# A change to a kernel

A Trainium2 kernel in raw Bass. Each change is traced through the code before it is run; then its result is given, and at the end why.

## The inputs

From the reference program:

~~~python
kernel_name = 'mk_adaln_ffn_d1_seqx_r4_35b4e8'
~~~

The reference program's inputs, by name, type and shape:

~~~text
x: float32 [128, 64, 1024]
cond_128: float32 [128, 128]
L0_cond_W0: float32 [128, 128]
L0_cond_b0: float32 [128]
L0_cond_W1: float32 [128, 128]
L0_cond_b1: float32 [128]
L0_cond_W2: float32 [128, 8]
L0_cond_b2: float32 [8]
L0_cond_weight: float32 [8, 64, 64, 1]
L0_cond_bias_k: float32 [8, 64]
L0_ffn_W_base: float32 [1024, 1024]
L0_ffn_b_base: float32 [1024]
L0_ffn_W_router: float32 [8, 1024]
L0_ffn_A: float32 [8, 16, 1024]
L0_ffn_B: float32 [8, 1024, 16]
~~~

## The kernel

This version passes the check below. Parts that the changes do not touch are left out, as marked.

~~~python
from contextlib import ExitStack
import numpy as np
import concourse.bass as bass
from concourse import mybir
ALU = mybir.AluOpType
ACT = mybir.ActivationFunctionType
F32 = mybir.dt.float32
F32R = mybir.dt.float32r
U32 = mybir.dt.uint32
AX_X = mybir.AxisListType.X
P = 128
BATCH, CH, D = 128, 64, 1024
HID = 128
KERNELS = 8
EXPERTS, RANK = 8, 16
ER = EXPERTS * RANK
PAIR = P // CH
TILES = BATCH // PAIR
UNITS = TILES // 2
BANK = 512
AR = ER + EXPERTS
WIDE = AR + D
HALF = WIDE // 2
PART = HALF // 2
CHUNKS = 4
XBLOCK = CHUNKS * P
WBLOCK = CHUNKS * HALF
CUTS = (0, 384, 772, WIDE)
PIECES = 3
LORA_SCALE = 2.0
ROUTE_STEPS = 9
B11, B21, T1, B22, T2, T4, T3 = range(7)
B12 = T4
PRODUCTS, FIRST_PRODUCTS, FIRST_SPLITS = 7, 8, 4
AT = {"A11": 1, "A12": 2, "S2": 3, "S1": 4, "S3": 5, "S4": 6, "A22": 7}
FIRST_PRODUCT = {("A11", B11): 1, ("A21", B11): 2, ("A12", B21): 3, ("A22", B21): 4, ("A11", B12): 5,
                 ("A21", B12): 6, ("A12", B22): 7, ("A22", B22): 8}
FIRST_SPLIT = {"A11": 1, "A21": 2, "A12": 3, "A22": 4}
FIRST_SLOT = {"A11": 0, "A12": 1, "A21": 2, "A22": 3}
WEIGHT = {"A11": B11, "A12": B21, "S2": T2, "S1": T1, "S3": T3, "S4": B22, "A22": T4}
SLOT = {"A11": 0, "A12": 1, "S2": 2, "S1": 3, "S3": 0, "S4": 1, "A22": 2}
SLOTS = 4
RAW = {"A11": 0, "A12": 1, "A21": 2, "A22": 3, "S2": 0, "S4": 1, "S3": 2}
SUM_AT = {"S1": 1, "S3": 2, "S2": 3, "S4": 4}
SMALL = {}
# ... lines 46 to 50 left out
SMALL_COLS = _at
KEEP_COLS = P + 2 * EXPERTS
GROUPS, GROUP_ROWS = 4, 32
GROUP_COLS = CH * CH // GROUPS
MIX_COLS = GROUP_COLS + P
O_BANK, T_BANK = 4, 7
def accumulators(u):
    return (0, 2) if u % 2 == 0 else (2, 0)
def out_columns(piece):
    first = max(CUTS[piece], AR)
    return slice(first - AR, CUTS[piece + 1] - AR), slice(first - CUTS[piece], CUTS[piece + 1] - CUTS[piece])
def build(nc, x, xT, small, keep, mix_w, wide, b_base, bT, out):
# ... lines 63 to 66 left out
    agg_w_dram = nc.dram_tensor("agg_w_rows", (BATCH * CH, CH), F32, kind="Internal").ap()
    agg_w_pairs = agg_w_dram.rearrange("(t p) o -> t p o", p=P)
    with ExitStack() as ctx:
        def sb(name, shape, dt=F32):
            return ctx.enter_context(nc.sbuf_tensor(name, shape, dt))
        def sem(name):
            return ctx.enter_context(nc.semaphore(name))
# ... lines 74 to 78 left out
        ones_r = sb("ones_r", [P, P], F32R)
# ... lines 80 to 100 left out
        with ExitStack() as start_ctx:
            def start_sb(name, shape, dt=F32):
                return start_ctx.enter_context(nc.sbuf_tensor(name, shape, dt))
# ... lines 104 to 107 left out
            small_sb = start_sb("small_sb", [P, SMALL_COLS])
            ones = start_sb("ones", [P, P])
# ... lines 110 to 121 left out
        b_hi = sb("b_hi", [P, D], F32R)
        b_lo = sb("b_lo", [P, D], F32R)
# ... lines 124 to 130 left out
        ps = ctx.enter_context(nc.psum_tensor("ps", [P, 8, BANK], F32))
        hwT = ps[:, T_BANK, 0:P]
        small_in = sem("small_in")
        keep_in = sem("keep_in")
        mix_w_in = sem("mix_w_in")
        b11_in = [sem("b11_in0"), sem("b11_in1")]
        b12_in = sem("b12_in")
        b21_in = sem("b21_in")
        b22_in = sem("b22_in")
        bT_in = sem("bT_in")
        bias_out_in = sem("bias_out_in")
        zeroed = sem("zeroed")
        ones_done = sem("ones_done")
# ... lines 144 to 155 left out
        w_lo_done = sem("w_lo_done")
        t_made = sem("t_made")
        b_hi_done = sem("b_hi_done")
        b_lo_done = sem("b_lo_done")
# ... lines 160 to 162 left out
        first_xT_in = [sem("first_xT_in0"), sem("first_xT_in1")]
# ... lines 164 to 168 left out
        x_lo_done = sem("x_lo_done")
# ... lines 170 to 172 left out
        product_mm = sem("product_mm")
# ... lines 174 to 176 left out
        z11_summed = sem("z11_summed")
# ... lines 178 to 197 left out
        SPLIT_AT = {"B11": 2, "B21": 3, "B12": 4, "T1": 5, "B22": 6, "T2": 7, "T3": 8, "T4": 9}
        B11_CHUNKS = [slice(0, 2), slice(2, 4)]
        T_AT = {"T1": 1, "T2": 2, "T4": 3, "T3": 4}
        def weight_parts(w):
            return (t3_hi, t3_lo) if w == T3 else (w_hi[:, w, :, :], w_lo[:, w, :, :])
        def chunked(stage):
            return stage.rearrange("p (j n) -> p j n", n=HALF)
        b11_stage = t_stage = chunked(w_stage[:, 0, :])
        b2_stage = t4_stage = chunked(w_stage[:, 1, :])
        b12_stage = chunked(b12_sb[:])
        b22_stage = chunked(b22_sb[:])
        bT_stage = x_sb[:, 1, :]
        def tile_no(u, side):
            return u * 2 + side
        def products(u, name):
            return u * PRODUCTS + (FIRST_PRODUCTS - PRODUCTS + AT[name])
        def splits(u, name):
            return u * PRODUCTS + (FIRST_SPLITS - PRODUCTS + AT[name])
        def sums(u, name):
            return u * 4 + (SUM_AT[name] - 4)
        def raw(name):
            return s1_sb[:] if name == "S1" else xT_sb[:, RAW[name], :]
        def halves(z):
            return z[:, 0:HALF].rearrange("p (k n) -> p k n", k=2), z[:, HALF:WIDE].rearrange("p (k n) -> p k n", k=2)
        z_hi_left, z_hi_right = halves(z_hi)
        z_lo_left, z_lo_right = halves(z_lo)
        def acc(first):
            return ps[:, first:first + 2, 0:PART]
        def columns(k):
            return slice(CUTS[k], CUTS[k + 1])
        def width(k):
            return CUTS[k + 1] - CUTS[k]
        def units(eng, unit):
            for u in (1, 2):
                unit(u, u, False, u == 1)
            with eng.Fori(0, (UNITS - 4) // 2) as turn:
                for i in range(2):
                    unit(turn * 2 + (3 + i), 1 + i, False)
            unit(UNITS - 1, 1, True)
        LAST = UNITS - 1
        block = ctx.enter_context(nc.Block())
        @block.sync
        def _(sp):
            def load_mix(u, side):
                pair = agg_w_pairs[tile_no(u, side)]
                for par in range(PAIR):
                    blk = slice(par * CH, (par + 1) * CH)
                    sp.dma_start(mix[blk, side, blk], pair[blk, :]).then_inc(mix_in[side], 16)
            def load_first_mix(side):
                for par in range(PAIR):
                    b, blk = side * PAIR + par, slice(par * CH, (par + 1) * CH)
                    sp.dma_start(mix[blk, side, blk], agg_w[b:b + 1, :].rearrange("b (i o) -> b i o", i=CH)
                                 ).then_inc(mix_in[side], 16)
            def load_xT(u):
                sp.dma_start(xT_sb[:].rearrange("p b n -> p (b n)"), xT_units[u]).then_inc(xT_in, 16)
            def store(u, side):
                sp.wait_ge(out_done, tile_no(u, side) + 1)
                sp.dma_start(out_tiles[tile_no(u, side)], x_sb[:, side, :]).then_inc(stored[side], 16)
            sp.dma_start(small_sb[:], small).then_inc(small_in, 16)
            sp.dma_start(xT_sb[:, 0, :], xT_units[0][:, 0:XBLOCK]).then_inc(first_xT_in[0], 16)
            for h, js in enumerate(B11_CHUNKS):
                cols = slice(js.start * HALF, js.stop * HALF)
                sp.dma_start(w_stage[:, 0, cols], wide_blocks[0][:, cols]).then_inc(b11_in[h], 16)
            sp.dma_start(keep_sb[:], keep).then_inc(keep_in, 16)
            sp.dma_start(xT_sb[:, 1:4, :].rearrange("p b n -> p (b n)"), xT_units[0][:, XBLOCK:]
                         ).then_inc(first_xT_in[1], 16)
            sp.dma_start(w_stage[:, 1, :], wide_blocks[2]).then_inc(b21_in, 16)
            for r in range(GROUPS):
                rows = slice(r * GROUP_ROWS, r * GROUP_ROWS + KERNELS)
                sp.dma_start(mix_w_sb[rows, :], mix_w[r * KERNELS:(r + 1) * KERNELS, :]).then_inc(mix_w_in, 16)
            sp.dma_start(b12_sb[:], wide_blocks[1]).then_inc(b12_in, 16)
            sp.dma_start(b22_sb[:], wide_blocks[3]).then_inc(b22_in, 16)
            sp.wait_ge(x_lo_done, FIRST_SPLITS)
            load_xT(1)
            sp.wait_ge(zeroed, 2)
            for n in range(2):
                sp.wait_ge(agg_done[n], 4)
            load_first_mix(0)
            load_first_mix(1)
            sp.dma_start(agg_w_dram.rearrange("(b i) o -> b (i o)", b=BATCH), agg_w[:]).then_inc(agg_w_out, 16)
            sp.dma_start(bias_out[:], b_base.partition_broadcast(P)).then_inc(bias_out_in, 16)
            for side in range(2):
                sp.wait_ge(mix_in[side], 16 * PAIR)
            sp.wait_ge(agg_w_out, 16)
            sp.dma_start(bT_stage, bT).then_inc(bT_in, 16)
            sp.wait_ge(mix_lo_done, 2)
            load_mix(1, 0)
            load_mix(1, 1)
            def unit(u, par, last, first=False):
                store(u - 1, 0)
                if not last:
                    sp.wait_ge(mix_lo_done, tile_no(u, 0) + 1)
                    load_mix(u + 1, 0)
                    sp.wait_ge(x_lo_done, splits(u, "A22"))
                    load_xT(u + 1)
                store(u - 1, 1)
                if not last:
                    sp.wait_ge(mix_lo_done, tile_no(u, 1) + 1)
                    load_mix(u + 1, 1)
            units(sp, unit)
            for side in range(2):
                store(LAST, side)
            for side in range(2):
                sp.wait_ge(stored[side], UNITS * 16)
        @block.tensor
        def _(pe):
            def block_part(bank, s, w, part, start, chunks=slice(0, CHUNKS)):
                dst, cols = ps[:, bank + part, 0:PART], slice(part * PART, (part + 1) * PART)
                high, low = weight_parts(w)
                for c in range(chunks.start, chunks.stop):
                    rows, last = slice(c * P, (c + 1) * P), c == CHUNKS - 1
                    first = start and c == 0
                    nc.tensor.matmul(dst, x_hi[:, s, rows], high[:, c, cols], start=first, stop=False,
                                     skip_group_check=True)
                    nc.tensor.matmul(dst, x_hi[:, s, rows], low[:, c, cols], start=False, stop=False,
                                     skip_group_check=True)
                    mm = nc.tensor.matmul(dst, x_lo[:, s, rows], high[:, c, cols], start=False, stop=last,
                                          skip_group_check=True)
                return mm
            def first_product(bank, name, w, start):
                for part in range(2):
                    mm = block_part(bank, FIRST_SLOT[name], w, part, start)
                mm.then_inc(product_mm, 1)
            def product_part(bank, name, part, start):
                return block_part(bank, SLOT[name], WEIGHT[name], part, start)
            def product(bank, name, start):
                for part in range(2):
                    mm = product_part(bank, name, part, start)
                mm.then_inc(product_mm, 1)
            def column_sums(bank, w, start=False, stop=False):
                high, low = weight_parts(w)
                for part in range(2):
                    dst, cols = ps[:, bank + part, 0:PART], slice(part * PART, (part + 1) * PART)
                    for c in range(CHUNKS):
                        nc.tensor.matmul(dst, ones_r[:], high[:, c, cols], start=start and c == 0, stop=False)
                        mm = nc.tensor.matmul(dst, ones_r[:], low[:, c, cols], start=False,
                                              stop=stop and c == CHUNKS - 1)
                if stop:
                    mm.then_inc(col_mm, 1)
            def mixed(side, k):
                dst = ps[:, O_BANK + k, 0:width(k)]
                nc.tensor.matmul(dst, mix_hi[:, side, :], z_hi[:, columns(k)], start=True, stop=False)
                nc.tensor.matmul(dst, mix_lo[:, side, :], z_hi[:, columns(k)], start=False, stop=False)
                return nc.tensor.matmul(dst, mix_hi[:, side, :], z_lo[:, columns(k)], start=False, stop=True)
            def mix_upper(u):
                pe.wait_ge(mix_lo_done, tile_no(u, 0) + 1)
                pe.wait_ge(z11_lo_done, u + 1)
                mixed(0, 0).then_inc(ar_mm, 1)
                pe.wait_ge(z12_lo_done, u + 1)
                mixed(0, 1)
                mixed(0, 2).then_inc(mixed_mm, 1)
            def mix_lower(u):
                pe.wait_ge(mix_lo_done, tile_no(u, 1) + 1)
                pe.wait_ge(z22_lo_done, u + 1)
                pe.wait_ge(out_done, tile_no(u, 0) + 1)
                mixed(1, 0).then_inc(ar_mm, 1)
                mixed(1, 1)
                mixed(1, 2).then_inc(mixed_mm, 1)
            def expert_part(stat, mov):
                for k in range(PIECES):
                    res, at = out_columns(k)
                    mm = nc.tensor.matmul(ps[:, O_BANK + k, at], stat[:], mov[:, res], start=False, stop=True,
                                          skip_group_check=True)
                return mm
            def experts(u, side):
                pe.wait_ge(hwT_hi_done, tile_no(u, side) + 1)
                expert_part(hwT_hi, b_hi)
                expert_part(hwT_hi, b_lo)
                pe.wait_ge(hwT_lo_done, tile_no(u, side) + 1)
                expert_part(hwT_lo, b_hi).then_inc(out_mm, 1)
            def transpose_hw(u, side):
                pe.wait_ge(hw_done, tile_no(u, side) + 1)
                nc.tensor.transpose(hwT, hw[:], ident).then_inc(hwT_mm, 1)
            def chain(dst, stat, mov, done):
                nc.tensor.matmul(dst, stat, mov, start=True, stop=True).then_inc(done, 1)
            def aggregate(half):
                for r in range(GROUPS):
                    rows = slice(r * GROUP_ROWS, r * GROUP_ROWS + KERNELS)
                    chain(ps[:, O_BANK + r, :], attT[rows, :], mix_w_sb[rows, half * BANK:(half + 1) * BANK], agg_mm)
            pe.wait_ge(small_in, 16)
            chain(ps[:, 4, 0:BATCH], small_sb[:, SMALL["w0"]], small_sb[:, SMALL["condT"]], cond_mm)
            pe.wait_ge(gelu_done, 1)
            chain(ps[:, 5, 0:BATCH], small_sb[:, SMALL["w1"]], h1T[:], cond_mm)
            pe.wait_ge(gelu_done, 2)
            chain(ps[:, 4, 0:KERNELS], h2T[:], small_sb[:, SMALL["w2"]], cond_mm)
            a, b = accumulators(0)
            pe.wait_ge(x_lo_done, FIRST_SPLIT["A11"])
            for h, js in enumerate(B11_CHUNKS):
                pe.wait_ge(w_lo_done, h + 1)
                for part in range(2):
                    mm = block_part(b, FIRST_SLOT["A11"], B11, part, True, js)
            mm.then_inc(product_mm, 1)
            pe.wait_ge(keep_in, 16)
            pe.wait_ge(att_step, 4)
            nc.tensor.transpose(ps[:, 5, 0:BATCH], att[:], ident).then_inc(cond_mm, 1)
            pe.wait_ge(x_lo_done, FIRST_SPLIT["A21"])
            first_product(a, "A21", B11, True)
            pe.wait_ge(mix_w_in, 16 * GROUPS)
            pe.wait_ge(attT_done, 1)
            aggregate(0)
            pe.wait_ge(x_lo_done, FIRST_SPLIT["A12"])
            pe.wait_ge(w_lo_done, SPLIT_AT["B21"])
            first_product(b, "A12", B21, False)
            for n in range(2):
                pe.wait_ge(agg_done[n], 2)
            aggregate(1)
            pe.wait_ge(x_lo_done, FIRST_SPLIT["A22"])
            first_product(a, "A22", B21, False)
            pe.wait_ge(ones_done, 1)
            for n in range(2):
                pe.wait_ge(agg_done[n], 4)
            chain(ps[:, O_BANK, 0:BATCH], mix_w_sb[0:KERNELS, GROUP_COLS:MIX_COLS], attT[0:KERNELS, :], agg_b_mm)
            column_sums(O_BANK + 2, B11, start=True)
            column_sums(O_BANK + 2, B21, stop=True)
            pe.wait_ge(w_lo_done, SPLIT_AT["B12"])
            pe.wait_ge(z11_summed, 1)
            first_product(b, "A11", B12, True)
            pe.wait_ge(agg_b_done, 2)
            first_product(O_BANK, "A21", B12, True)
            pe.wait_ge(col_sum_done, 1)
            column_sums(O_BANK + 2, B12, start=True)
            pe.wait_ge(w_lo_done, SPLIT_AT["B22"])
            first_product(b, "A12", B22, False)
            first_product(O_BANK, "A22", B22, False)
            column_sums(O_BANK + 2, B22, stop=True)
            pe.wait_ge(z22_summed, 1)
            pe.wait_ge(col_sum_done, 2)
            mix_upper(0)
            def unit(u, par, last, first=False):
                a, b = accumulators(par)
                pe.wait_ge(z12_summed, u)
                pe.wait_ge(x_lo_done, splits(u, "A11"))
                product(a, "A11", True)
                pe.wait_ge(z21_lo_done, u)
                pe.wait_ge(x_lo_done, splits(u, "A12"))
                product_part(b, "A12", 0, True)
                transpose_hw(u - 1, 0)
                product_part(b, "A12", 1, True).then_inc(product_mm, 1)
                if first:
                    pe.wait_ge(b_lo_done, 1)
                experts(u - 1, 0)
                pe.wait_ge(p1_saved, u)
                if first:
                    pe.wait_ge(w_lo_done, SPLIT_AT["T2"])
                pe.wait_ge(x_lo_done, splits(u, "S2"))
                product(a, "S2", False)
                mix_lower(u - 1)
                pe.wait_ge(z11_summed, u + 1)
                pe.wait_ge(x_lo_done, splits(u, "S1"))
                product(b, "S1", True)
                pe.wait_ge(u2_saved, u)
                if first:
                    pe.wait_ge(w_lo_done, SPLIT_AT["T3"])
                pe.wait_ge(x_lo_done, splits(u, "S3"))
                product_part(a, "S3", 0, False)
                transpose_hw(u - 1, 1)
                product_part(a, "S3", 1, False).then_inc(product_mm, 1)
                experts(u - 1, 1)
                pe.wait_ge(p5_saved, u)
                pe.wait_ge(x_lo_done, splits(u, "S4"))
                product(b, "S4", False)
                pe.wait_ge(z22_summed, u + 1)
                if first:
                    pe.wait_ge(w_lo_done, SPLIT_AT["T4"])
                pe.wait_ge(x_lo_done, splits(u, "A22"))
                product(a, "A22", False)
                pe.wait_ge(out_done, tile_no(u - 1, 1) + 1)
                mix_upper(u)
# ... lines 466 to 473 left out
        def _(act):
            def x_high(name):
                nc.scalar.copy(x_hi[:, SLOT[name], :], raw(name)).then_inc(x_hi_done, 1)
            def mix_high(u, side):
                act.wait_ge(mix_in[side], u * (16 * PAIR) + 16 * PAIR)
                nc.scalar.copy(mix_hi[:, side, :], mix[:, side, :]).then_inc(mix_hi_done, 1)
            def gate(u, side):
                act.wait_ge(routed, tile_no(u, side) * ROUTE_STEPS + 4)
                nc.scalar.activation(ratio[:], top_gap[:], ACT.Exp).then_inc(ratio_done, 1)
            def hwT_high(u, side):
                act.wait_ge(hwT_mm, tile_no(u, side) + 1)
                nc.scalar.copy(hwT_hi[:], hwT).then_inc(hwT_hi_done, 1)
            def save(dst, first, done):
                nc.scalar.copy(dst[:], acc(first)).then_inc(done, 1)
            def z11_high(u):
                act.wait_ge(z11_summed, u + 1)
                nc.scalar.copy(z_hi_left, sum1[:]).then_inc(z11_hi_done, 1)
            def z12_high(u):
                act.wait_ge(z12_summed, u + 1)
                nc.scalar.copy(z_hi_right, sum2[:]).then_inc(z12_hi_done, 1)
            def z21_high(u, a):
                act.wait_ge(mixed_mm, tile_no(u, 0) + 1)
                act.wait_ge(product_mm, u * PRODUCTS + FIRST_PRODUCTS)
                nc.scalar.copy(z_hi_left, acc(a)).then_inc(z21_hi_done, 1)
            def z22_high(u):
                act.wait_ge(z22_summed, u + 1)
                nc.scalar.copy(z_hi_right, sum3[:]).then_inc(z22_hi_done, 1)
            def first_x_high(name):
                nc.scalar.copy(x_hi[:, FIRST_SLOT[name], :], xT_sb[:, RAW[name], :]).then_inc(x_hi_done, 1)
            def split_weight(n, stage, js=slice(0, CHUNKS)):
                nc.scalar.copy(weight_parts(n)[0][:, js, :], stage[:, js, :]).then_inc(w_hi_done, 1)
            def aggregated(half):
                for r in range(2, GROUPS):
                    act.wait_ge(agg_mm, half * GROUPS + r + 1)
                    at = r * GROUP_COLS + half * BANK
                    nc.scalar.copy(agg_w[:, at:at + BANK], ps[:, O_BANK + r, :]).then_inc(agg_done[1], 1)
            def column_sum(half):
                act.wait_ge(col_mm, half + 1)
                cols = col_sum[:, half * HALF:(half + 1) * HALF].rearrange("p (k n) -> p k n", k=2)
                nc.scalar.copy(cols, acc(O_BANK + 2)).then_inc(col_sum_done, 1)
            act.wait_ge(small_in, 16)
            act.wait_ge(cond_mm, 1)
            nc.scalar.activation(h1T[:], ps[:, 4, 0:BATCH], ACT.Gelu,
                                 bias=small_sb[:, SMALL["b0"]]).then_inc(gelu_done, 1)
            act.wait_ge(cond_mm, 2)
            nc.scalar.activation(h2T[:], ps[:, 5, 0:BATCH], ACT.Gelu,
                                 bias=small_sb[:, SMALL["b1"]]).then_inc(gelu_done, 1)
            act.wait_ge(first_xT_in[0], 16)
            first_x_high("A11")
            act.wait_ge(b11_in[0], 16)
            split_weight(B11, b11_stage, B11_CHUNKS[0])
            act.wait_ge(att_step, 2)
            nc.scalar.activation(score_exp[:], score[:], ACT.Exp, bias=neg_max[:, 0:1],
                                 accum_out=exp_sum[:, 0:1]).then_inc(score_exped, 1)
            act.wait_ge(b11_in[1], 16)
            split_weight(B11, b11_stage, B11_CHUNKS[1])
            act.wait_ge(first_xT_in[1], 16)
            first_x_high("A21")
            act.wait_ge(cond_mm, 4)
            nc.scalar.copy(attT[:], ps[:, 5, 0:BATCH]).then_inc(attT_done, 1)
            act.wait_ge(b21_in, 16)
            split_weight(B21, b2_stage)
            first_x_high("A12")
            first_x_high("A22")
            aggregated(0)
            act.wait_ge(zeroed, 2)
            nc.scalar.copy(ones_r[:], ones[:]).then_inc(ones_done, 1)
            act.wait_ge(b12_in, 16)
            split_weight(B12, b12_stage)
            aggregated(1)
            a, b = accumulators(0)
            act.wait_ge(product_mm, FIRST_PRODUCT["A12", B21])
            save(sum1, b, z11_summed)
            act.wait_ge(t_made, T_AT["T1"])
            split_weight(T1, t_stage)
            act.wait_ge(b22_in, 16)
            split_weight(B22, b22_stage)
            z11_high(0)
            column_sum(0)
            for side in range(2):
                mix_high(0, side)
            act.wait_ge(t_made, T_AT["T2"])
            split_weight(T2, t_stage)
            act.wait_ge(xT_in, 16)
            act.wait_ge(product_mm, FIRST_PRODUCT["A11", B12])
            x_high("A11")
            act.wait_ge(product_mm, FIRST_PRODUCT["A12", B22])
            save(sum2, b, z12_summed)
            z12_high(0)
            x_high("A12")
            act.wait_ge(product_mm, FIRST_PRODUCT["A22", B22])
            save(sum3, O_BANK, z22_summed)
            column_sum(1)
            act.wait_ge(t_made, T_AT["T3"])
            split_weight(T3, t_stage)
            act.wait_ge(bT_in, 16)
            nc.scalar.copy(b_hi[:], bT_stage).then_inc(b_hi_done, 1)
            split_weight(T4, t4_stage)
            def unit(u, par, last, first=False):
                a, b = accumulators(par)
                z21_high(u - 1, b)
                act.wait_ge(s_made, sums(u, "S2"))
                x_high("S2")
                x_high("S1")
                z22_high(u - 1)
                gate(u - 1, 0)
                mix_high(u, 0)
                act.wait_ge(product_mm, products(u, "A11"))
                save(sum1, a, p1_saved)
                x_high("S3")
                hwT_high(u - 1, 0)
                act.wait_ge(s_made, sums(u, "S4"))
                act.wait_ge(product_mm, products(u, "A12"))
                x_high("S4")
                act.wait_ge(product_mm, products(u, "S2"))
                save(sum2, a, u2_saved)
                x_high("A22")
                act.wait_ge(mixed_mm, tile_no(u - 1, 1) + 1)
                mix_high(u, 1)
                gate(u - 1, 1)
                act.wait_ge(product_mm, products(u, "S1"))
                save(sum3, b, p5_saved)
                hwT_high(u - 1, 1)
                z11_high(u)
                if not last:
                    act.wait_ge(xT_in, u * 16 + 16)
                    act.wait_ge(product_mm, products(u, "S3"))
                    x_high("A11")
                z12_high(u)
                if not last:
                    act.wait_ge(product_mm, products(u, "S4"))
                    x_high("A12")
            units(act, unit)
            z21_high(LAST, accumulators(LAST)[0])
            z22_high(LAST)
            gate(LAST, 0)
# ... lines 610 to 613 left out
        def _(pool):
            nc.gpsimd.memset(ones[:], 1.0).then_inc(zeroed, 1)
            nc.gpsimd.memset(mix[:], 0.0).then_inc(zeroed, 1)
            def mix_low(u, side):
                pool.wait_ge(mix_hi_done, tile_no(u, side) + 1)
                nc.gpsimd.tensor_tensor(mix_lo[:, side, :], mix[:, side, :], mix_hi[:, side, :].bitcast(F32),
                                        ALU.subtract).then_inc(mix_lo_done, 1)
            def add_x(u, side):
                t = tile_no(u, side)
                pool.wait_ge(biased, t + 1)
                pool.dma_start(x_sb[:, side, :], x_tiles[t], accum_op=ALU.add).then_inc(x_in[side], 16)
# ... lines 625 to 627 left out
            add_x(0, 1)
            def unit(u, par, last, first=False):
                mix_low(u, 0)
                mix_low(u, 1)
                add_x(u, 0)
                add_x(u, 1)
            units(pool, unit)
        @block.vector
        def _(dve):
            def x_low(u, name):
                dve.wait_ge(x_hi_done, splits(u, name))
                nc.vector.tensor_tensor(x_lo[:, SLOT[name], :], raw(name), x_hi[:, SLOT[name], :].bitcast(F32),
                                        ALU.subtract).then_inc(x_lo_done, 1)
            def make_s1(u):
                nc.vector.tensor_tensor(raw("S1"), raw("A21"), raw("A22"), ALU.add).then_inc(s_made, 1)
            def make_s3(u):
                dve.wait_ge(s_made, sums(u, "S1"))
                nc.vector.tensor_tensor(raw("S3"), raw("A11"), raw("A21"), ALU.subtract).then_inc(s_made, 1)
            def make_s2(u):
                dve.wait_ge(s_made, sums(u, "S3"))
                nc.vector.tensor_tensor(raw("S2"), raw("S1"), raw("A11"), ALU.subtract).then_inc(s_made, 1)
            def make_s4(u):
                dve.wait_ge(s_made, sums(u, "S2"))
                nc.vector.tensor_tensor(raw("S4"), raw("A12"), raw("S2"), ALU.subtract).then_inc(s_made, 1)
            def add_acc(dst, first, done):
                nc.vector.tensor_tensor(dst[:], acc(first), dst[:], ALU.add).then_inc(done, 1)
            def z11_low(u):
                dve.wait_ge(z11_hi_done, u + 1)
                nc.vector.tensor_tensor(z_lo_left, sum1[:], z_hi_left.bitcast(F32), ALU.subtract
                                        ).then_inc(z11_lo_done, 1)
            def z12_low(u):
                dve.wait_ge(z12_hi_done, u + 1)
                nc.vector.tensor_tensor(z_lo_right, sum2[:], z_hi_right.bitcast(F32), ALU.subtract
                                        ).then_inc(z12_lo_done, 1)
            def z21_low(u, a):
                dve.wait_ge(z21_hi_done, u + 1)
                nc.vector.tensor_tensor(z_lo_left, acc(a), z_hi_left.bitcast(F32), ALU.subtract
                                        ).then_inc(z21_lo_done, 1)
            def z22_low(u):
                dve.wait_ge(z22_hi_done, u + 1)
                nc.vector.tensor_tensor(z_lo_right, sum3[:], z_hi_right.bitcast(F32), ALU.subtract
                                        ).then_inc(z22_lo_done, 1)
            def route(u, side):
                t = tile_no(u, side)
                step = t * ROUTE_STEPS
                dve.wait_ge(ar_mm, t + 1)
                logits, lora = slice(ER, AR), slice(0, ER)
                nc.vector.scalar_tensor_tensor(ar[:, logits], col_sum[:, logits], agg_b[:, bass.ds(t, 1)],
                                               ps[:, O_BANK, logits], ALU.mult, ALU.add).then_inc(routed, 1)
                dve.wait_ge(routed, step + 1)
                nc.vector.scalar_tensor_tensor(ar[:, lora], col_sum[:, lora], agg_b[:, bass.ds(t, 1)],
                                               ps[:, O_BANK, lora], ALU.mult, ALU.add).then_inc(routed, 1)
                nc.vector.max(top_val[:], ar[:, logits]).then_inc(routed, 1)
                dve.wait_ge(routed, step + 3)
                nc.vector.tensor_tensor(top_gap[:], top_val[:, 1:2], top_val[:, 0:1],
                                        ALU.subtract).then_inc(routed, 1)
                nc.vector.max_index(top_idx[:], top_val[:], ar[:, logits]).then_inc(routed, 1)
                dve.wait_ge(routed, step + 5)
                nc.vector.tensor_tensor(picked[:], expert_no,
                                        top_idx[:, 0:2].unsqueeze(2).to_broadcast([P, 2, EXPERTS]),
                                        ALU.is_equal).then_inc(routed, 1)
                dve.wait_ge(ratio_done, t + 1)
                nc.vector.tensor_scalar(scaled_sum[:], ratio[:], 1.0 / LORA_SCALE, 1.0 / LORA_SCALE,
                                        ALU.mult, ALU.add).then_inc(routed, 1)
                dve.wait_ge(routed, step + 6)
                nc.vector.scalar_tensor_tensor(expert_w[:], picked[:, 1, :], ratio[:, 0:1], picked[:, 0, :],
                                               ALU.mult, ALU.add).then_inc(routed, 1)
                dve.wait_ge(routed, step + 7)
                nc.vector.reciprocal(first_w[:], scaled_sum[:]).then_inc(routed, 1)
                dve.wait_ge(routed, step + 9)
                nc.vector.scalar_tensor_tensor(
                    hw[:].rearrange("p (e r) -> p e r", e=EXPERTS),
                    ar[:, lora].rearrange("p (e r) -> p e r", e=EXPERTS), first_w[:, 0:1],
                    expert_w[:].unsqueeze(2).to_broadcast([P, EXPERTS, RANK]), ALU.mult, ALU.mult).then_inc(hw_done, 1)
            def hwT_low(u, side):
                dve.wait_ge(hwT_hi_done, tile_no(u, side) + 1)
                nc.vector.tensor_tensor(hwT_lo[:], hwT, hwT_hi[:].bitcast(F32), ALU.subtract).then_inc(hwT_lo_done, 1)
            def result(u, side):
                t = tile_no(u, side)
                dve.wait_ge(x_in[side], u * 16 + 16)
                dve.wait_ge(out_mm, t + 1)
                res, at = out_columns(0)
                nc.vector.tensor_tensor(x_sb[:, side, res], ps[:, O_BANK, at], x_sb[:, side, res], ALU.add)
                rest = x_sb[:, side, res.stop:D].rearrange("p (k n) -> p k n", k=2)
                nc.vector.tensor_tensor(rest, ps[:, O_BANK + 1:O_BANK + 3, out_columns(1)[1]], rest,
                                        ALU.add).then_inc(out_done, 1)
            def put_biases(u, side):
                nc.vector.scalar_tensor_tensor(x_sb[:, side, :], col_sum[:, AR:WIDE],
                                               agg_b[:, bass.ds(tile_no(u, side), 1)], bias_out[:], ALU.mult, ALU.add
                                               ).then_inc(biased, 1)
            def split_weight(n, at, stage, js=slice(0, CHUNKS)):
                dve.wait_ge(w_hi_done, at)
                high, low = weight_parts(n)
                nc.vector.tensor_tensor(low[:, js, :], stage[:, js, :], high[:, js, :].bitcast(F32),
                                        ALU.subtract).then_inc(w_lo_done, 1)
            def first_x_low(name):
                dve.wait_ge(x_hi_done, FIRST_SPLIT[name])
                nc.vector.tensor_tensor(x_lo[:, FIRST_SLOT[name], :], xT_sb[:, RAW[name], :],
                                        x_hi[:, FIRST_SLOT[name], :].bitcast(F32), ALU.subtract).then_inc(x_lo_done, 1)
            def make_t(dst, left, right):
                nc.vector.tensor_tensor(dst, left, right, ALU.subtract).then_inc(t_made, 1)
            def aggregated(half):
                for r in range(2):
                    dve.wait_ge(agg_mm, half * GROUPS + r + 1)
                    at = r * GROUP_COLS + half * BANK
                    nc.vector.tensor_copy(agg_w[:, at:at + BANK], ps[:, O_BANK + r, :]).then_inc(agg_done[0], 1)
            nc.vector.memset(att[:], 0.0).then_inc(att_step, 1)
            first_x_low("A11")
            split_weight(B11, 1, b11_stage, B11_CHUNKS[0])
            dve.wait_ge(small_in, 16)
            dve.wait_ge(cond_mm, 3)
            nc.vector.tensor_tensor(score[:], ps[:, 4, 0:KERNELS], small_sb[:, SMALL["b2"]],
                                    ALU.add).then_inc(att_scored, 1)
            dve.wait_ge(att_scored, 1)
            nc.vector.tensor_reduce(neg_max[:], score[:], AX_X, ALU.max, negate=True).then_inc(att_step, 1)
            dve.wait_ge(score_exped, 1)
            nc.vector.reciprocal(exp_inv[:], exp_sum[:]).then_inc(att_step, 1)
            dve.wait_ge(att_step, 3)
            nc.vector.tensor_scalar(att[:].rearrange("p (r k) -> p r k", r=GROUPS)[:, :, 0:KERNELS],
                                    score_exp[:].unsqueeze(1).to_broadcast([P, GROUPS, KERNELS]),
                                    exp_inv[:, 0:1], None, ALU.mult).then_inc(att_step, 1)
            split_weight(B11, 2, b11_stage, B11_CHUNKS[1])
            first_x_low("A21")
            split_weight(B21, SPLIT_AT["B21"], b2_stage)
            first_x_low("A12")
            first_x_low("A22")
            aggregated(0)
            dve.wait_ge(b12_in, 16)
            dve.wait_ge(w_lo_done, SPLIT_AT["B11"])
            make_t(t_stage, b12_stage, b11_stage)
            split_weight(B12, SPLIT_AT["B12"], b12_stage)
            aggregated(1)
            dve.wait_ge(agg_b_mm, 1)
            for par in range(PAIR):
                rows = slice(par * CH, (par + 1) * CH)
                of_tiles = ps[rows, O_BANK, 0:BATCH].rearrange("p (t par) -> p t par", par=PAIR)[:, :, par]
                nc.vector.tensor_copy(agg_b[rows, :], of_tiles).then_inc(agg_b_done, 1)
            split_weight(T1, SPLIT_AT["T1"], t_stage)
            split_weight(B22, SPLIT_AT["B22"], b22_stage)
            dve.wait_ge(w_lo_done, SPLIT_AT["T1"])
            dve.wait_ge(t_made, T_AT["T1"])
            make_t(t_stage, b22_stage, t_stage)
            z11_low(0)
            dve.wait_ge(xT_in, 16)
            make_s1(1)
            make_s3(1)
            split_weight(T2, SPLIT_AT["T2"], t_stage)
            make_t(t4_stage, b2_stage, t_stage)
            x_low(1, "A11")
            z12_low(0)
            dve.wait_ge(w_lo_done, SPLIT_AT["T2"])
            dve.wait_ge(t_made, T_AT["T4"])
            make_t(t_stage, b22_stage, b12_stage)
            x_low(1, "A12")
            dve.wait_ge(x_lo_done, splits(1, "A11"))
            make_s2(1)
            dve.wait_ge(bias_out_in, 16)
            dve.wait_ge(agg_w_out, 16)
            dve.wait_ge(col_sum_done, 2)
            put_biases(0, 0)
            def unit(u, par, last, first=False):
                a, b = accumulators(par)
                z21_low(u - 1, b)
                route(u - 1, 0)
                x_low(u, "S2")
                z22_low(u - 1)
                if first:
                    dve.wait_ge(b_hi_done, 1)
                    nc.vector.tensor_tensor(b_lo[:], bT_stage, b_hi[:].bitcast(F32), ALU.subtract
                                            ).then_inc(b_lo_done, 1)
                hwT_low(u - 1, 0)
                x_low(u, "S1")
                dve.wait_ge(p1_saved, u)
                dve.wait_ge(product_mm, products(u, "A12"))
                add_acc(sum1, b, z11_summed)
                result(u - 1, 0)
                if first:
                    split_weight(T3, SPLIT_AT["T3"], t_stage)
                    dve.wait_ge(b_lo_done, 1)
                    put_biases(0, 1)
                x_low(u, "S3")
                dve.wait_ge(x_lo_done, splits(u, "A12"))
                make_s4(u)
                x_low(u, "S4")
                x_low(u, "A22")
                if first:
                    split_weight(T4, SPLIT_AT["T4"], t4_stage)
                route(u - 1, 1)
                hwT_low(u - 1, 1)
                dve.wait_ge(stored[0], u * 16)
                z11_low(u)
                put_biases(u, 0)
                dve.wait_ge(p5_saved, u)
                dve.wait_ge(product_mm, products(u, "S3"))
                add_acc(sum3, a, z22_summed)
                result(u - 1, 1)
                if not last:
                    dve.wait_ge(xT_in, u * 16 + 16)
                    make_s1(u + 1)
                    make_s3(u + 1)
                    x_low(u + 1, "A11")
                dve.wait_ge(u2_saved, u)
                dve.wait_ge(product_mm, products(u, "S4"))
                add_acc(sum2, b, z12_summed)
                z12_low(u)
                if not last:
                    x_low(u + 1, "A12")
                    dve.wait_ge(x_lo_done, splits(u + 1, "A11"))
                    dve.wait_ge(stored[1], u * 16)
                    make_s2(u + 1)
                else:
                    dve.wait_ge(stored[1], u * 16)
                put_biases(u, 1)
# ... lines 841 to 849 left out
def kernel(x, cond_128, L0_cond_W0, L0_cond_b0, L0_cond_W1, L0_cond_b1, L0_cond_W2, L0_cond_b2,
# ... lines 851 to 853 left out
    def lay(a):
        return np.ascontiguousarray(a)
    x = np.asarray(x)
    small = np.zeros((P, SMALL_COLS), x.dtype)
# ... lines 858 to 866 left out
    keep[:, P:] = np.tile(np.arange(EXPERTS), 2)
# ... lines 868 to 872 left out
    mix_w[:, :, GROUP_COLS:] = np.tile(np.asarray(L0_cond_bias_k), (1, PAIR))
# ... lines 874 to 884 left out
    ins = [nc.dram_tensor("in_" + name, a.shape, mybir.dt.from_np(a.dtype), kind="ExternalInput").ap()
           for name, a in arrays.items()]
    out = nc.dram_tensor("result", (BATCH * CH, D), F32, kind="ExternalOutput").ap()
# ... lines 888 to 891 left out
~~~

## The check

Each version is built for the chip and then run in the instruction-level simulator with its race detector on. The run must end, and the outputs must be finite and agree with the reference within bounds. A version can fail by a data race, a semaphore race, a deadlock, NaN or inf, wrong values, a read of memory that it has not written, or a refusal by the build. The simulator fills memory that was never written with NaN and refuses most reads of bytes that still belong to an earlier tile.

## Change 1, to the kernel above

~~~diff
--- before.py
+++ after.py
@@ -253,11 +253,12 @@
             def store(u, side):
                 sp.wait_ge(out_done, tile_no(u, side) + 1)
                 sp.dma_start(out_tiles[tile_no(u, side)], x_sb[:, side, :]).then_inc(stored[side], 16)
-            sp.dma_start(small_sb[:], small).then_inc(small_in, 16)
             sp.dma_start(xT_sb[:, 0, :], xT_units[0][:, 0:XBLOCK]).then_inc(first_xT_in[0], 16)
             for h, js in enumerate(B11_CHUNKS):
                 cols = slice(js.start * HALF, js.stop * HALF)
                 sp.dma_start(w_stage[:, 0, cols], wide_blocks[0][:, cols]).then_inc(b11_in[h], 16)
+                if h == 0:
+                    sp.dma_start(small_sb[:], small).then_inc(small_in, 16)
             sp.dma_start(keep_sb[:], keep).then_inc(keep_in, 16)
             sp.dma_start(xT_sb[:, 1:4, :].rearrange("p b n -> p (b n)"), xT_units[0][:, XBLOCK:]
                          ).then_inc(first_xT_in[1], 16)
@@ -374,44 +375,48 @@
                 for r in range(GROUPS):
                     rows = slice(r * GROUP_ROWS, r * GROUP_ROWS + KERNELS)
                     chain(ps[:, O_BANK + r, :], attT[rows, :], mix_w_sb[rows, half * BANK:(half + 1) * BANK], agg_mm)
+            a, b = accumulators(0)
+            pe.wait_ge(x_lo_done, FIRST_SPLIT["A11"])
+            pe.wait_ge(w_lo_done, 1)
+            for part in range(2):
+                block_part(b, FIRST_SLOT["A11"], B11, part, True, B11_CHUNKS[0])
             pe.wait_ge(small_in, 16)
             chain(ps[:, 4, 0:BATCH], small_sb[:, SMALL["w0"]], small_sb[:, SMALL["condT"]], cond_mm)
+            pe.wait_ge(w_lo_done, 2)
+            for part in range(2):
+                mm = block_part(b, FIRST_SLOT["A11"], B11, part, True, B11_CHUNKS[1])
+            mm.then_inc(product_mm, 1)
             pe.wait_ge(gelu_done, 1)
             chain(ps[:, 5, 0:BATCH], small_sb[:, SMALL["w1"]], h1T[:], cond_mm)
+            pe.wait_ge(x_lo_done, FIRST_SPLIT["A21"])
+            block_part(a, FIRST_SLOT["A21"], B11, 0, True)
             pe.wait_ge(gelu_done, 2)
             chain(ps[:, 4, 0:KERNELS], h2T[:], small_sb[:, SMALL["w2"]], cond_mm)
-            a, b = accumulators(0)
-            pe.wait_ge(x_lo_done, FIRST_SPLIT["A11"])
-            for h, js in enumerate(B11_CHUNKS):
-                pe.wait_ge(w_lo_done, h + 1)
-                for part in range(2):
-                    mm = block_part(b, FIRST_SLOT["A11"], B11, part, True, js)
-            mm.then_inc(product_mm, 1)
+            block_part(a, FIRST_SLOT["A21"], B11, 1, True).then_inc(product_mm, 1)
+            pe.wait_ge(x_lo_done, FIRST_SPLIT["A12"])
+            pe.wait_ge(w_lo_done, SPLIT_AT["B21"])
+            block_part(b, FIRST_SLOT["A12"], B21, 0, False)
             pe.wait_ge(keep_in, 16)
             pe.wait_ge(att_step, 4)
             nc.tensor.transpose(ps[:, 5, 0:BATCH], att[:], ident).then_inc(cond_mm, 1)
-            pe.wait_ge(x_lo_done, FIRST_SPLIT["A21"])
-            first_product(a, "A21", B11, True)
+            block_part(b, FIRST_SLOT["A12"], B21, 1, False).then_inc(product_mm, 1)
             pe.wait_ge(mix_w_in, 16 * GROUPS)
             pe.wait_ge(attT_done, 1)
             aggregate(0)
-            pe.wait_ge(x_lo_done, FIRST_SPLIT["A12"])
-            pe.wait_ge(w_lo_done, SPLIT_AT["B21"])
-            first_product(b, "A12", B21, False)
+            pe.wait_ge(x_lo_done, FIRST_SPLIT["A22"])
+            first_product(a, "A22", B21, False)
             for n in range(2):
                 pe.wait_ge(agg_done[n], 2)
             aggregate(1)
-            pe.wait_ge(x_lo_done, FIRST_SPLIT["A22"])
-            first_product(a, "A22", B21, False)
+            pe.wait_ge(w_lo_done, SPLIT_AT["B12"])
+            pe.wait_ge(z11_summed, 1)
+            first_product(b, "A11", B12, True)
             pe.wait_ge(ones_done, 1)
             for n in range(2):
                 pe.wait_ge(agg_done[n], 4)
             chain(ps[:, O_BANK, 0:BATCH], mix_w_sb[0:KERNELS, GROUP_COLS:MIX_COLS], attT[0:KERNELS, :], agg_b_mm)
             column_sums(O_BANK + 2, B11, start=True)
             column_sums(O_BANK + 2, B21, stop=True)
-            pe.wait_ge(w_lo_done, SPLIT_AT["B12"])
-            pe.wait_ge(z11_summed, 1)
-            first_product(b, "A11", B12, True)
             pe.wait_ge(agg_b_done, 2)
             first_product(O_BANK, "A21", B12, True)
             pe.wait_ge(col_sum_done, 1)
@@ -511,41 +516,40 @@
                 act.wait_ge(col_mm, half + 1)
                 cols = col_sum[:, half * HALF:(half + 1) * HALF].rearrange("p (k n) -> p k n", k=2)
                 nc.scalar.copy(cols, acc(O_BANK + 2)).then_inc(col_sum_done, 1)
+            act.wait_ge(first_xT_in[0], 16)
+            first_x_high("A11")
+            for h, js in enumerate(B11_CHUNKS):
+                act.wait_ge(b11_in[h], 16)
+                split_weight(B11, b11_stage, js)
+            act.wait_ge(first_xT_in[1], 16)
+            first_x_high("A21")
             act.wait_ge(small_in, 16)
             act.wait_ge(cond_mm, 1)
             nc.scalar.activation(h1T[:], ps[:, 4, 0:BATCH], ACT.Gelu,
                                  bias=small_sb[:, SMALL["b0"]]).then_inc(gelu_done, 1)
+            act.wait_ge(b21_in, 16)
+            split_weight(B21, b2_stage)
             act.wait_ge(cond_mm, 2)
             nc.scalar.activation(h2T[:], ps[:, 5, 0:BATCH], ACT.Gelu,
                                  bias=small_sb[:, SMALL["b1"]]).then_inc(gelu_done, 1)
-            act.wait_ge(first_xT_in[0], 16)
-            first_x_high("A11")
-            act.wait_ge(b11_in[0], 16)
-            split_weight(B11, b11_stage, B11_CHUNKS[0])
+            first_x_high("A12")
+            first_x_high("A22")
             act.wait_ge(att_step, 2)
             nc.scalar.activation(score_exp[:], score[:], ACT.Exp, bias=neg_max[:, 0:1],
                                  accum_out=exp_sum[:, 0:1]).then_inc(score_exped, 1)
-            act.wait_ge(b11_in[1], 16)
-            split_weight(B11, b11_stage, B11_CHUNKS[1])
-            act.wait_ge(first_xT_in[1], 16)
-            first_x_high("A21")
+            act.wait_ge(zeroed, 2)
+            nc.scalar.copy(ones_r[:], ones[:]).then_inc(ones_done, 1)
             act.wait_ge(cond_mm, 4)
             nc.scalar.copy(attT[:], ps[:, 5, 0:BATCH]).then_inc(attT_done, 1)
-            act.wait_ge(b21_in, 16)
-            split_weight(B21, b2_stage)
-            first_x_high("A12")
-            first_x_high("A22")
-            aggregated(0)
-            act.wait_ge(zeroed, 2)
-            nc.scalar.copy(ones_r[:], ones[:]).then_inc(ones_done, 1)
             act.wait_ge(b12_in, 16)
             split_weight(B12, b12_stage)
-            aggregated(1)
+            aggregated(0)
             a, b = accumulators(0)
             act.wait_ge(product_mm, FIRST_PRODUCT["A12", B21])
             save(sum1, b, z11_summed)
             act.wait_ge(t_made, T_AT["T1"])
             split_weight(T1, t_stage)
+            aggregated(1)
             act.wait_ge(b22_in, 16)
             split_weight(B22, b22_stage)
             z11_high(0)
@@ -557,6 +561,8 @@
             act.wait_ge(xT_in, 16)
             act.wait_ge(product_mm, FIRST_PRODUCT["A11", B12])
             x_high("A11")
+            act.wait_ge(bT_in, 16)
+            nc.scalar.copy(b_hi[:], bT_stage).then_inc(b_hi_done, 1)
             act.wait_ge(product_mm, FIRST_PRODUCT["A12", B22])
             save(sum2, b, z12_summed)
             z12_high(0)
@@ -564,11 +570,6 @@
             act.wait_ge(product_mm, FIRST_PRODUCT["A22", B22])
             save(sum3, O_BANK, z22_summed)
             column_sum(1)
-            act.wait_ge(t_made, T_AT["T3"])
-            split_weight(T3, t_stage)
-            act.wait_ge(bT_in, 16)
-            nc.scalar.copy(b_hi[:], bT_stage).then_inc(b_hi_done, 1)
-            split_weight(T4, t4_stage)
             def unit(u, par, last, first=False):
                 a, b = accumulators(par)
                 z21_high(u - 1, b)
@@ -585,12 +586,17 @@
                 act.wait_ge(s_made, sums(u, "S4"))
                 act.wait_ge(product_mm, products(u, "A12"))
                 x_high("S4")
+                if first:
+                    act.wait_ge(t_made, T_AT["T3"])
+                    split_weight(T3, t_stage)
                 act.wait_ge(product_mm, products(u, "S2"))
                 save(sum2, a, u2_saved)
                 x_high("A22")
                 act.wait_ge(mixed_mm, tile_no(u - 1, 1) + 1)
                 mix_high(u, 1)
                 gate(u - 1, 1)
+                if first:
+                    split_weight(T4, t4_stage)
                 act.wait_ge(product_mm, products(u, "S1"))
                 save(sum3, b, p5_saved)
                 hwT_high(u - 1, 1)
@@ -733,36 +739,36 @@
                     nc.vector.tensor_copy(agg_w[:, at:at + BANK], ps[:, O_BANK + r, :]).then_inc(agg_done[0], 1)
             nc.vector.memset(att[:], 0.0).then_inc(att_step, 1)
             first_x_low("A11")
-            split_weight(B11, 1, b11_stage, B11_CHUNKS[0])
+            for h, js in enumerate(B11_CHUNKS):
+                split_weight(B11, h + 1, b11_stage, js)
+            first_x_low("A21")
+            split_weight(B21, SPLIT_AT["B21"], b2_stage)
             dve.wait_ge(small_in, 16)
             dve.wait_ge(cond_mm, 3)
             nc.vector.tensor_tensor(score[:], ps[:, 4, 0:KERNELS], small_sb[:, SMALL["b2"]],
                                     ALU.add).then_inc(att_scored, 1)
             dve.wait_ge(att_scored, 1)
             nc.vector.tensor_reduce(neg_max[:], score[:], AX_X, ALU.max, negate=True).then_inc(att_step, 1)
+            first_x_low("A12")
             dve.wait_ge(score_exped, 1)
             nc.vector.reciprocal(exp_inv[:], exp_sum[:]).then_inc(att_step, 1)
             dve.wait_ge(att_step, 3)
             nc.vector.tensor_scalar(att[:].rearrange("p (r k) -> p r k", r=GROUPS)[:, :, 0:KERNELS],
                                     score_exp[:].unsqueeze(1).to_broadcast([P, GROUPS, KERNELS]),
                                     exp_inv[:, 0:1], None, ALU.mult).then_inc(att_step, 1)
-            split_weight(B11, 2, b11_stage, B11_CHUNKS[1])
-            first_x_low("A21")
-            split_weight(B21, SPLIT_AT["B21"], b2_stage)
-            first_x_low("A12")
             first_x_low("A22")
-            aggregated(0)
             dve.wait_ge(b12_in, 16)
             dve.wait_ge(w_lo_done, SPLIT_AT["B11"])
             make_t(t_stage, b12_stage, b11_stage)
+            aggregated(0)
             split_weight(B12, SPLIT_AT["B12"], b12_stage)
             aggregated(1)
+            split_weight(T1, SPLIT_AT["T1"], t_stage)
             dve.wait_ge(agg_b_mm, 1)
             for par in range(PAIR):
                 rows = slice(par * CH, (par + 1) * CH)
                 of_tiles = ps[rows, O_BANK, 0:BATCH].rearrange("p (t par) -> p t par", par=PAIR)[:, :, par]
                 nc.vector.tensor_copy(agg_b[rows, :], of_tiles).then_inc(agg_b_done, 1)
-            split_weight(T1, SPLIT_AT["T1"], t_stage)
             split_weight(B22, SPLIT_AT["B22"], b22_stage)
             dve.wait_ge(w_lo_done, SPLIT_AT["T1"])
             dve.wait_ge(t_made, T_AT["T1"])
@@ -774,6 +780,8 @@
             split_weight(T2, SPLIT_AT["T2"], t_stage)
             make_t(t4_stage, b2_stage, t_stage)
             x_low(1, "A11")
+            dve.wait_ge(b_hi_done, 1)
+            nc.vector.tensor_tensor(b_lo[:], bT_stage, b_hi[:].bitcast(F32), ALU.subtract).then_inc(b_lo_done, 1)
             z12_low(0)
             dve.wait_ge(w_lo_done, SPLIT_AT["T2"])
             dve.wait_ge(t_made, T_AT["T4"])
@@ -791,31 +799,27 @@
                 route(u - 1, 0)
                 x_low(u, "S2")
                 z22_low(u - 1)
-                if first:
-                    dve.wait_ge(b_hi_done, 1)
-                    nc.vector.tensor_tensor(b_lo[:], bT_stage, b_hi[:].bitcast(F32), ALU.subtract
-                                            ).then_inc(b_lo_done, 1)
                 hwT_low(u - 1, 0)
                 x_low(u, "S1")
                 dve.wait_ge(p1_saved, u)
                 dve.wait_ge(product_mm, products(u, "A12"))
                 add_acc(sum1, b, z11_summed)
                 result(u - 1, 0)
+                x_low(u, "S3")
+                dve.wait_ge(x_lo_done, splits(u, "A12"))
+                make_s4(u)
+                x_low(u, "S4")
                 if first:
                     split_weight(T3, SPLIT_AT["T3"], t_stage)
                     dve.wait_ge(b_lo_done, 1)
                     put_biases(0, 1)
-                x_low(u, "S3")
-                dve.wait_ge(x_lo_done, splits(u, "A12"))
-                make_s4(u)
-                x_low(u, "S4")
                 x_low(u, "A22")
-                if first:
-                    split_weight(T4, SPLIT_AT["T4"], t4_stage)
                 route(u - 1, 1)
                 hwT_low(u - 1, 1)
                 dve.wait_ge(stored[0], u * 16)
                 z11_low(u)
+                if first:
+                    split_weight(T4, SPLIT_AT["T4"], t4_stage)
                 put_biases(u, 0)
                 dve.wait_ge(p5_saved, u)
                 dve.wait_ge(product_mm, products(u, "S3"))
~~~

### Trace

1. Hunks in order.
 - SP: the `small_sb` load moves behind the first half of `w_stage[:, 0]`; `small_in`.
 - PE prelude: conditioning chains (banks 4, 5), products (banks 0-3), `aggregate` and `column_sums` (banks 4-7) are reordered; product 5 (A11 by B12) now precedes the `agg_b` chain.
 - ACT prelude: x and weight copies go before the Gelus; `ones_r`, `aggregated(0)` and `aggregated(1)` move.
 - ACT: `b_hi` moves before `save(sum2...)`; T3 and T4 splits move into unit 1.
 - DVE prelude: same reordering; T1 low goes before `agg_b`; `b_lo` comes before `z12_low(0)`.
 - DVE unit 1: T3 low, `put_biases(0, 1)` and T4 low move later.

2. Do the counted semaphores still match their constants?
 - `w_hi_done` on ACT: B11 halves 1, 2, B21 3, B12 4, T1 5, B22 6, T2 7, T3 8, T4 9. DVE lows follow the same order, as `SPLIT_AT` says.
 - `x_hi_done`: A11, A21, A12, A22 = 1 to 4, as `FIRST_SPLIT`; unit 1 A11 is 1*7+(4-7+1)=5.
 - `product_mm`: A11·B11 1, A21·B11 2, A12·B21 3, A22·B21 4, A11·B12 5, then 6, 7, 8.
 - `t_made` is T1, T2, T4, T3. `cond_mm` is three chains, then the transpose. `att_step` is 1 to 4 on DVE.
 - Each has a single incrementing engine, so no wait can be met by different increments.

3. Does the start run without a cycle? PE first waits `x_lo_done` 1 and `w_lo_done` 1; ACT and DVE supply both without conditioning. PE then issues chain 1 and waits `w_lo_done` 2. ACT copies A21, waits `cond_mm` 1, does Gelu 1, then splits B21. DVE does A21 low, B21 low (`w_hi_done` 3), then waits `cond_mm` 3. PE reaches chain 3 through `gelu_done` 2, needing only A21 low in between. A12 low follows the reduce; ACT issues A12 and A22 high before waiting `att_step` 2. PE's `x_lo_done` 3 is therefore met, then Exp, reciprocal and att give `att_step` 4. The transpose releases `attT`, with `ones_r` before it needing only `zeroed`.

4. Banks at the start. Accumulators are a = 0, 1 and b = 2, 3. Bank 4: chain 1 is read by ACT, chain 3 follows `gelu_done` 2, and DVE's score read ends before `att_step` 4, before `aggregate(0)`. Bank 5: chain 2 is read by Gelu 2, the transpose comes after that, and `attT_done` precedes `aggregate`. In the split A11 product, `first = start and c == 0` is false for chunks 2 and 3, so the second half accumulates although it passes `True`. Other matmuls between the parts land in other banks, so, by the Trainium skill's PSUM page, their start flags clear nothing in banks 0-3.

5. Could the aggregation order lock? ACT: B12, `aggregated(0)` (`agg_mm` 3, 4), `save(sum1...)` on product 3, T1, `aggregated(1)`. DVE: make T1, `aggregated(0)`, B12 low, `aggregated(1)`, T1 low, then `agg_b`. PE: aggregate(0), product 4, `agg_done` 2, aggregate(1), `w_lo_done` 4 and `z11_summed` 1, product 5, `agg_done` 4, the `agg_b` chain. T1 high needs `t_made` 1 and product 3, both before aggregate(1). T1 low needs `w_hi_done` 5, before `agg_b_mm`. Nothing waits backwards. Product 5 overwrites banks 2, 3 only after the save; its slot 5 weights are B12 until T4, which shares the index.

6. T4 over B12: `column_sum(1)` waits `col_mm` 2, which follows all B12 products and sums on PE, and ACT issues it before unit 1. The T4 split is later still, so slot 5 is free.

7. `b_hi` is the risky move. The allocation `b_hi = sb(...)` follows the start-context tensors, so its bytes may be theirs. Which tensors of lines 104-121 lie there, and whether `b12_sb` or `b22_sb` is one, is left out. Suspicion: product 5 no longer follows the `agg_b` chain, which reads `mix_w_sb` and `attT`. ACT's earlier `column_sum(0)` waits `col_mm` 1, behind that chain; the Trainium skill's TensorE page says matmuls finish in program order. So those reads are done. For `agg_w`, `bT_in` is issued after `agg_w_out` 16 and both `mix_in` waits, so its DMA reads are done too.

8. What was lost from `b_hi`'s ordering is the wait for `t_made` 4, the read of `b22_stage` and `b12_stage` for T3. That would matter only if `b_hi` or `b_lo` shared bytes with those stages. The printed lines show no such overlap. `agg_w` has 4096 columns; `put_biases(0, 0)` waits `agg_w_out` before writing `x_sb`, and `bT` waits it as well, which suggests that late tensors lie over `agg_w`. `b_hi`, `b_lo` and `x_sb` together come to 4096 columns. That supports a safe layout but does not prove it.

9. Data and progress for `b_lo`: DVE waits `b_hi_done` 1 after `x_low(1, "A11")`. ACT reaches `b_hi` after T2, `xT_in` 16, product 5 and `bT_in`; none needs `z12_low(0)`. `bT_stage` is `x_sb[:, 1, :]`; its first overwrite, `put_biases(0, 1)`, still waits `b_lo_done` 1. PE still waits it before `experts(0, 0)`.

10. `save(sum1...)` now precedes `aggregated(1)`. Its PSUM source is banks 2, 3, complete at product 3, while `aggregate(1)` uses 4-7. Its destination could alias a start tensor, but before the change it was unordered with the `agg_b` chain and with the `agg_w` DMAs. What it newly precedes includes `aggregated(1)` and PE's `aggregate(1)`; these touch `mix_w_sb`, `attT` and `agg_w`, the same tensors.

11. Unit 1, T3. ACT: `x_high("S4")`, `t_made` 4, T3 split, then product S2. PE does S2 on T2 without T3. DVE: S3 low, `make_s4`, S4 low, T3 low on `w_hi_done` 8. `x_high("S4")` needs `make_s4` and product A12, both earlier. PE's S3 waits `w_lo_done` 8. `t_stage` has no later writer.

12. Unit 1, T4. ACT: gate(0, 1), T4 split, then product S1. Gate needs `routed`, which DVE gives in `route(0, 1)` after A22 low; that needs `mix_lower(0)`, before S1 on PE. DVE `hwT_low(0, 1)` needs ACT's `hwT_high`, fed by the transpose inside S3; T3 low is already issued by then. T4 low follows `z11_low(1)` and finds `w_hi_done` 9. PE needs it only after `z22_summed` 2, which DVE then adds on product S3.

13. `put_biases(0, 1)` is later, so Pool's `add_x(0, 1)` and the unit's `mix_low(1, 0)` behind it are later. `mix_lo_done` 3 is needed by SP after `store(0, 0)` is issued, and by `mix_upper(1)` at the unit's end; S4 low depends on neither. `biased` still counts (0,0), (0,1), (1,0), (1,1).

14. Transform staging: T1 is written over B11 after `w_lo_done` 2; T2 over T1 after `w_lo_done` 5; T3 over T2 after `w_lo_done` 7 and `t_made` 3. These guards survive.

15. Weighing: no broken count, cycle or bank conflict turns up. The riskiest new access is the early write of `b_hi`; `column_sum(0)`'s wait on `col_mm` and SP's `agg_w_out` wait before `bT` close it, except for an unseen overlap with `b12_sb` or `b22_sb`. A pass is expected, with a data race there as the alternative.

Verdict before the run: it passes the check (chance of passing: 75 in 100).

### Result

The version passed the check.

## Why change 1 passed

A near version deadlocked:

~~~text
DeadlockException: Deadlock detected!
simulate(): machine quiescent with 8 timeline(s) still parked — deadlock:
  Core 0: DVE waits for ACT, ACT waits for DVE.
  The program has branches, so an instruction said to be still to come may never run.
  Core 0: DVE is stuck at I-2413 (TensorTensor, kernel.py:727): w_hi_done (Sem124) is 7 and must be >= 8. ACT I-1910 (TensorCopy, kernel.py:509) would add 1, but comes 2 instructions after I-1907, where ACT is stuck; 1 more instruction would add to it.
[cut]
~~~

From that version to this one:

~~~diff
--- before.py
+++ after.py
@@ -806,19 +806,19 @@
                 add_acc(sum1, b, z11_summed)
                 result(u - 1, 0)
+                x_low(u, "S3")
+                dve.wait_ge(x_lo_done, splits(u, "A12"))
+                make_s4(u)
+                x_low(u, "S4")
                 if first:
                     split_weight(T3, SPLIT_AT["T3"], t_stage)
                     dve.wait_ge(b_lo_done, 1)
                     put_biases(0, 1)
-                x_low(u, "S3")
-                dve.wait_ge(x_lo_done, splits(u, "A12"))
-                make_s4(u)
-                x_low(u, "S4")
                 x_low(u, "A22")
-                if first:
-                    split_weight(T4, SPLIT_AT["T4"], t4_stage)
                 route(u - 1, 1)
                 hwT_low(u - 1, 1)
                 dve.wait_ge(stored[0], u * 16)
                 z11_low(u)
+                if first:
+                    split_weight(T4, SPLIT_AT["T4"], t4_stage)
                 put_biases(u, 0)
                 dve.wait_ge(p5_saved, u)
~~~

The place most easily broken is unit 1, where the T3 and T4 splits now sit among work in which ACT and DVE feed each other. On ACT, `act.wait_ge(s_made, sums(u, "S4"))` and `x_high("S4")` come before `split_weight(T3, t_stage)`. DVE must therefore issue `make_s4(u)` before it waits for T3's high half. This version does: `x_low(u, "S3")`, `make_s4(u)`, `x_low(u, "S4")`, then the T3 low.

The near version put the T3 low first. Its message shows DVE held with `w_hi_done` at 7, needing 8. ACT's I-1910 would add that one, but ACT is stuck earlier at I-1907, likely the `s_made` wait for S4 (the message does not name it). `make_s4` stood behind the stuck DVE instruction, so the cycle closed.

The second move in the same diff cures another cycle, read from the code and not run by itself. The near version's T4 low stood before `route(u - 1, 1)`, while ACT's T4 split follows `gate(u - 1, 1)`, which waits for that route's `routed`. Here the T4 low follows `z11_low(u)`, and ACT's T4 split precedes `z11_high(u)`.

The rule comes from the code: each engine runs its block in order, so the two lists must agree on every handover.

On a chip. No chip run of this version is shown, and a pass in the simulator leaves that open.

The trace in hindsight. The forecast was right. Steps 11 and 12 decided it: they walk both engines' orders around T3 and T4 and find each producer ahead of its consumer.

Step 8 is false in "What was lost from `b_hi`'s ordering is the wait for `t_made` 4". Five waits no longer precede the copy: `product_mm` 7, `product_mm` 8, `col_mm` 2, `t_made` 4 and `z12_summed` 1, the last fed by ACT's own `save(sum2, b, z12_summed)`. Step 10 is also loose in saying that the save "newly precedes" PE's `aggregate(1)`: PE waits for `z11_summed` only after it, so the two are unordered.

Steps 7, 8 and 10 rest on allocations in left-out lines, and step 8's layout is a guess from column totals. The pass with the race detector on settles in the simulator that the early `b_hi` and `save(sum1, b, z11_summed)` writes meet no unordered access.

To carry over. When paired high and low splits are moved into a loop body on two engines, list both engines' orders there and check that neither waits for a split that the other has placed behind something the waiting engine itself still owes.
